# A change to a kernel

A Trainium2 kernel in raw Bass. Each change is traced through the code before it is run; then its result is given, and at the end why.

## The inputs

From the reference program:

~~~python
kernel_name = 'mk_dlrm_tower_d1_rec_r8_bd5c98'
~~~

The reference program's inputs, by name, type and shape:

~~~text
dense_ctx: float32 [2048, 16]
ids: int32 [2048, 26]
tbl_0: float32 [125000, 32]
tbl_1: float32 [1250, 32]
tbl_2: float32 [125000, 32]
tbl_3: float32 [12500, 32]
tbl_4: float32 [1250, 32]
tbl_5: float32 [125000, 32]
tbl_6: float32 [12500, 32]
tbl_7: float32 [12500, 32]
tbl_8: float32 [12500, 32]
tbl_9: float32 [1000, 32]
tbl_10: float32 [12500, 32]
tbl_11: float32 [1250, 32]
tbl_12: float32 [1000, 32]
tbl_13: float32 [12500, 32]
tbl_14: float32 [1250, 32]
tbl_15: float32 [125000, 32]
tbl_16: float32 [1000, 32]
tbl_17: float32 [1000, 32]
tbl_18: float32 [1250, 32]
tbl_19: float32 [1250, 32]
tbl_20: float32 [125000, 32]
tbl_21: float32 [1250, 32]
tbl_22: float32 [1250, 32]
tbl_23: float32 [1000, 32]
tbl_24: float32 [125000, 32]
tbl_25: float32 [1250, 32]
W_top1: float32 [272, 512]
b_top1: float32 [512]
W_top2: float32 [512, 256]
b_top2: float32 [256]
W_top3: float32 [256, 1]
L0_rec_W1: float32 [128, 26, 26]
L0_rec_b1: float32 [128]
L0_rec_W2: float32 [128, 128, 26]
L0_rec_b2: float32 [128]
~~~

## The kernel

This version passes the check below. Parts that the changes do not touch are left out, as marked.

~~~python
import concourse.bass as bass
from concourse import mybir
from contextlib import ExitStack
F32 = mybir.dt.float32
ALU = mybir.AluOpType
ACT = mybir.ActivationFunctionType
F16 = mybir.dt.float16
BF16 = mybir.dt.bfloat16
P = 128
TOKENS, FIELDS, EMB, DENSE = 2048, 26, 32, 16
H1, H2, TOP1, TOP2 = 128, 128, 512, 256
TILES = TOKENS // P
TILES_PER_BLOCK = 2
BLOCKS = TILES // TILES_PER_BLOCK
BLOCK = TILES_PER_BLOCK * P
G = P // EMB
STEPS = P // G
HALF = STEPS // 2
HALVES = 2 * TILES_PER_BLOCK
BANK_STEPS = 4
BANKS_PER_HALF = HALF // BANK_STEPS
BANKS_PER_TILE = 2 * BANKS_PER_HALF
BANKS_PER_BLOCK = TILES_PER_BLOCK * BANKS_PER_TILE
SMALL_FIELDS = (17,)
SMALL_ROWS = 1000
NSMALL = len(SMALL_FIELDS)
PER_PART = 8
SMALL_PARTS = SMALL_ROWS // PER_PART
SPLITS = 3
FIRST_SMALL = TILES_PER_BLOCK
SMALL_TILES = TILES - FIRST_SMALL
NA, NB_, NC = 9, 9, 8
A0, B0, C0 = 0, 9, 18
OFF_AB = [2 * sum(NA - x for x in range(d)) for d in range(NA)]
WITHIN_AB = NA * (NA + 1)
OFF_C = [WITHIN_AB + sum(NC - x for x in range(d)) for d in range(NC)]
WITHIN = WITHIN_AB + NC * (NC + 1) // 2
CROSS = NA * NB_
MIXED = NA + NB_
RAW_AB = CROSS + 1
SECOND = RAW_AB + MIXED
COLS = WITHIN + SECOND
ONE = FIELDS
FIELDS1 = FIELDS + 1
SECOND_FROM = 3
SECOND_FIELDS = FIELDS1 - SECOND_FROM
KEPT = NC + 1
ROW_B = NA * FIELDS
WID_B = FIELDS - B0
ROW_C = ROW_B + NB_ * WID_B
PAIRS = ROW_C + NC * NC
W = PAIRS + 1
GRAM_FIELDS = NC - 1
GRAM = GRAM_FIELDS * MIXED
ALL2 = SECOND + MIXED
ONE2, ONE1, SLOT_GRAM = NC, NC + 1, NC + 2
SLOTS = NC + 3
DENSE_PAIRS = [(a, b) for a in range(SPLITS) for b in range(SPLITS) if a + b < 2 * SPLITS - 2]
STACK = len(DENSE_PAIRS)
def build(nc, dense_ctx, ids, tables, w_top1, b_top1, w_top2, b_top2, w_top3, w1, b1, w2, b2, out):
    ctx = ExitStack()
    with ctx:
        def sb(name, shape, dt=F32):
            return ctx.enter_context(nc.sbuf_tensor(name, shape, dt))
        def sem(name):
            return ctx.enter_context(nc.semaphore(name))
# ... lines 67 to 108 left out
        dense_all = sb("dense_all", [P, TOKENS])
        dense_t = dense_all[:, 0:TOKENS // 2].bitcast(BF16)
        dense_parts = dense_all[:, TOKENS // 2:TOKENS].bitcast(BF16).rearrange(
            "p (t s d) -> p t s d", s=STACK, d=DENSE)
        dense_w = sb("dense_w", [P, TOP1], BF16)
        identity_b = sb("identity_b", [P, P], BF16)
        y_now = sb("y_now", [1, BLOCK])
        found = sb("found", [P, SMALL_TILES, NSMALL * EMB])
        identity16 = sb("identity16", [P, P], F16)
        ids16 = sb("ids16", [P, TILES, NSMALL], F16)
        row_int = sb("row_int", [P, PER_PART], mybir.dt.int32)
        row_of = sb("row_of", [P, PER_PART])
# ... lines 121 to 134 left out
        acc_first = [ctx.enter_context(nc.psum_tensor(f"acc_first{i}", [P, 512], F32)) for i in range(2)]
        acc_second = [ctx.enter_context(nc.psum_tensor(f"acc_second{i}", [P, 512], F32)) for i in range(2)]
        acc_z = [ctx.enter_context(nc.psum_tensor(f"acc_z{i}", [P, 512], F32)) for i in range(2)]
        acc_mlp = [ctx.enter_context(nc.psum_tensor(f"acc_mlp{i}", [P, 512], F32)) for i in range(2)]
# ... lines 139 to 165 left out
        triples_done = sem("triples_done")
        triples_copied = sem("triples_copied")
        row_int_ready = sem("row_int_ready")
        small_consts = sem("small_consts")
# ... lines 170 to 174 left out
        found_copied = sem("found_copied")
        gram_ready = sem("gram_ready")
        z_done = sem("z_done")
        z_copied = sem("z_copied")
        mlp_done = sem("mlp_done")
        mlp_copied = sem("mlp_copied")
        y_stored = sem("y_stored")
        w2_jobs = [range(j, min(j + 4, FIELDS)) for j in range(0, FIELDS, 4)]
        dense_jobs = [range(t, t + 4) for t in range(0, TILES, 4)]
        wide1_jobs = [range(j, min(j + 4, FIELDS1)) for j in range(0, FIELDS1, 4)]
        wide2_jobs = [range(j, min(j + 4, SLOTS)) for j in range(0, SLOTS, 4)]
        per_bank = 512 // (NSMALL * P)
        ids_jobs = [range(t, min(t + per_bank, SMALL_TILES)) for t in range(0, SMALL_TILES, per_bank)]
        W2_FROM = len(ids_jobs)
        SUMS_FROM = W2_FROM + len(w2_jobs)
        WIDE1_FROM = SUMS_FROM + FIELDS
        WIDE2_FROM = WIDE1_FROM + len(wide1_jobs)
        DENSE_FROM = WIDE2_FROM + len(wide2_jobs)
        JOBS = DENSE_FROM + len(dense_jobs)
        LOOK_UP_FROM = 3
        assert NA == BANKS_PER_TILE + 1
        OWN_COPIES = 2 * (NA + NB_ + NC)
        RES1, RES2 = TOP1 // P, TOP2 // P
        RESULTS = RES1 + RES2 + 1
        MLP_AFTER = {1: 0, 3: 1, 5: 2, 7: 3, 11: 4, BANKS_PER_BLOCK - 1: 5}
        PARTS = BLOCKS - 1 + TILES_PER_BLOCK
        WHOLE = slice(0, BLOCK)
        LAST = BLOCKS - 1
        LAST_PARTS = [(LAST + q, LAST, slice(P * q, P * (q + 1))) for q in range(TILES_PER_BLOCK)]
        TILE_MLP_AFTER = {0: 0, 1: 1, 2: 2, 3: 3, 5: 4, BANKS_PER_TILE - 1: 5}
        HALF_STEPS = G + 1 + NA + NC + 1
        def pair_column(l0, d):
            return OFF_C[d] if l0 == C0 else OFF_AB[d] + (NB_ - d) * (l0 == B0)
        def pair_run(c0, num, row, wid, n, d):
            return sums[:, c0:c0 + num, row + d:row + d + (wid + 1) * (n - d - 1) + 1:wid + 1]
        def wait_for(eng, semaphore, value):
            if not isinstance(value, int) or value > 0:
                eng.wait_ge(semaphore, value)
        block = ctx.enter_context(nc.Block())
        @block.sync
        def _(sp):
            by_lane = ids.rearrange("(n t g) f -> g t n f", g=G, t=STEPS)
            for g in range(G):
                sp.dma_start(ids_all[EMB * g:EMB * (g + 1), :, :], by_lane[g]).then_inc(ids_loaded, 16)
            for n, f in enumerate(SMALL_FIELDS):
                sp.dma_start(small_rows[:, PER_PART * EMB * n:PER_PART * EMB * (n + 1)],
                             tables[f].rearrange("(p a) k -> p (a k)", a=PER_PART)).then_inc(small_rows_loaded, 16)
            sp.dma_start(w2_rows, w2).then_inc(w2_loaded, 16)
            sp.dma_start(w1_rows[:, :], w1.rearrange("i l m -> i (l m)")).then_inc(w1_loaded, 16)
            sp.dma_start(pair_w[:, PAIRS:W], b1.rearrange("(p o) -> p o", o=1)).then_inc(w1_loaded, 16)
            sp.dma_start(dense_rows[:, :, :], dense_ctx.rearrange("(n p) d -> p n d", p=P)).then_inc(
                dense_loaded, 16)
            for dst, src in (
                (bias[:, 0:1], b1.rearrange("(p o) -> p o", o=1)),
                (bias[:, 1:2], b2.rearrange("(p o) -> p o", o=1)),
                (bias_top1[:, :], b_top1.rearrange("(m p) -> p m", p=P)),
                (bias_top2[:, :], b_top2.rearrange("(m p) -> p m", p=P)),
                (top3[:, :], w_top3.rearrange("(m p) o -> p (m o)", p=P)),
                (top1[:, :, :], w_top1[0:H1 + H2, :].rearrange("(m p) n -> p m n", p=P)),
                (top1_dense[:, :], w_top1[H1 + H2:H1 + H2 + DENSE, :]),
                (top2[:, :, :], w_top2.rearrange("(m p) n -> p m n", p=P)),
            ):
                sp.dma_start(dst, src, allow_slow_non_contiguous=True).then_inc(small_loaded, 16)
            def store_y(part, i, cols):
                sp.wait_ge(mlp_copied, (part + 1) * RESULTS)
                sp.dma_start(out.rearrange("n o -> o n")[:, BLOCK * i + cols.start:BLOCK * i + cols.stop],
                             y_now[:, cols]).then_inc(y_stored, 16)
            sp.wait_ge(top_split, 2 * SPLITS - 1)
            for n, (_a, b) in enumerate(DENSE_PAIRS):
                sp.dma_start(dense_w[DENSE * n:DENSE * (n + 1), :], top_parts[:, b, :]).then_inc(dense_w_loaded, 16)
            all_parts = [(i, i, WHOLE) for i in range(BLOCKS - 1)] + LAST_PARTS
            for part, i, cols in all_parts:
                sp.wait_ge(triples_copied, 2 * BANKS_PER_TILE * (i * TILES_PER_BLOCK + cols.stop // P))
                for c in range(GRAM_FIELDS):
                    sp.dma_start(gram[MIXED * c:MIXED * (c + 1), cols],
                                 trip2[RAW_AB:RAW_AB + MIXED, c, cols]).then_inc(gram_ready, 16)
                sp.dma_start(trip2[SECOND:ALL2, NC, cols],
                             trip2[RAW_AB:RAW_AB + MIXED, NC - 1, cols]).then_inc(gram_ready, 16)
                if part > 0:
                    store_y(*all_parts[part - 1])
            store_y(*all_parts[-1])
            sp.wait_ge(y_stored, 16 * PARTS)
        @block.gpsimd
        def _(pool):
            nc.gpsimd.memset(identity[:, :], 1.0).then_inc(identity_ones, 1)
            pool.wait_ge(identity_ones, 1)
            nc.gpsimd.affine_select(out=identity[:, :], in_=identity[:, :], compare_op=ALU.is_equal,
                                    fill=0.0, base=0, pattern=[[-1, P]],
                                    channel_multiplier=1).then_inc(identity_ready, 1)
            nc.gpsimd.iota(row_int[:, :], pattern=[[1, PER_PART]], base=0,
                           channel_multiplier=PER_PART).then_inc(row_int_ready, 1)
            pool.wait_ge(ids_loaded, 16 * G)
            def gather_block(i, fields):
                for q in range(TILES_PER_BLOCK):
                    wait_for(pool, rows_free, i * TILES_PER_BLOCK + (q - 1))
                    nc.gpsimd.tensor_copy(ids_now[:, q, :], ids_all[:, i * TILES_PER_BLOCK + q, :]).then_inc(
                        ids_copied, 1)
                    pool.wait_ge(ids_copied, i * TILES_PER_BLOCK + (q + 1))
                    pool.sem_inc(tiles_begun, 1)
                    for f in fields:
                        nc.gpsimd.indirect_dma_start(
                            out=rows[q % 2][:, EMB * f:EMB * (f + 1)], out_offset=None, in_=tables[f],
                            in_offset=bass.IndirectOffsetOnAxis(ids_now[:, q, f:f + 1], 0),
                        ).then_inc(gathered[q % 2], 16)
            gather_block(0, range(FIELDS))
            with pool.Fori(1, BLOCKS) as i:
                gather_block(i, [f for f in range(FIELDS) if f not in SMALL_FIELDS])
        @block.vector
        def _(dve):
            def set_diag(n):
                for h in (n, n + 1):
                    nc.vector.memset(diag[h].rearrange("p t j g -> p (t j g)").bitcast(BF16), 0.0).then_inc(consts_ready, 1)
                dve.wait_ge(consts_ready, 1 + n * (1 + G) + 2)
                for h in (n, n + 1):
                    for g in range(G):
                        nc.vector.memset(diag[h][EMB * g:EMB * (g + 1), :, ONE, g], 1.0).then_inc(consts_ready, 1)
                dve.wait_ge(consts_ready, 1 + (n + 2) * (1 + G))
            def set_ones(n):
                for h in (n, n + 1):
                    nc.vector.memset(pairs[h][:, :, WITHIN + CROSS:WITHIN + RAW_AB], 1.0).then_inc(ones_ready, 1)
                dve.wait_ge(ones_ready, n + 2)
# ... lines 296 to 300 left out
            dve.wait_ge(ids_loaded, 16 * G)
            for n, f in enumerate(SMALL_FIELDS):
                nc.vector.tensor_copy(ids16[:, :, n], ids_all[:, :, f]).then_inc(small_consts, 1)
            nc.vector.memset(wide2[:, :, :], 0.0).then_inc(consts_ready, 1)
# ... lines 305 to 307 left out
            ml = w1_rows[:, :].rearrange("p (m l) -> p l m", l=FIELDS)
            for l0, n, wid, at in ((A0, NA, FIELDS, 0), (B0, NB_, WID_B, ROW_B), (C0, NC, NC, ROW_C)):
                m0 = FIELDS - wid
                nc.vector.tensor_tensor(
                    pair_w[:, at:at + n * wid].rearrange("p (l m) -> p l m", m=wid),
                    lm[:, l0:l0 + n, m0:FIELDS], ml[:, l0:l0 + n, m0:FIELDS], ALU.add).then_inc(pair_w_raw, 1)
            dve.wait_ge(pair_w_raw, 3)
            for l0, n, wid, at in ((A0, NA, FIELDS, 0), (B0, NB_, WID_B, ROW_B), (C0, NC, NC, ROW_C)):
                first = l0 * (FIELDS + 1)
                nc.vector.tensor_copy(pair_w[:, at:at + (wid + 1) * (n - 1) + 1:wid + 1],
                                      w1_rows[:, first:first + (FIELDS + 1) * (n - 1) + 1:FIELDS + 1]
                                      ).then_inc(pair_w_ready, 1)
            dve.wait_ge(pair_w_ready, 3)
            nc.vector.tensor_copy(sums[:, ONE, :], pair_w[:, :]).then_inc(wide_step, 1)
            steps = [1]
            def settle():
                dve.wait_ge(wide_step, steps[0])
            def step(ins):
                steps[0] += 1
                ins.then_inc(wide_step, 1)
            def make_weights():
                dve.wait_ge(ring_emptied, WIDE1_FROM)
                settle()
                def strided(first, stride, n, lo, num, by):
                    v = sums_flat[:, first:first + stride * n].rearrange("p (l x) -> p x l", x=stride)
                    return v[:, lo:lo + by * (num - 1) + 1:by, :]
                groups = (
                    (A0, NA, 0, FIELDS, [(B0, NB_ + NC, 0, FIELDS, B0, 1)]),
                    (B0, NB_, ROW_B, WID_B, [(A0, NA, B0, 1, 0, FIELDS), (C0, NC, ROW_B, WID_B, NB_, 1)]),
                    (C0, NC, ROW_C, NC, [(A0, NA, C0, 1, 0, FIELDS), (B0, NB_, ROW_B + NB_, 1, 0, WID_B)]),
                )
                for second in (False, True):
                    for l0, n, row, wid, others in groups:
                        for c0, num, base, per_l, lo, by in others:
# ... lines 342 to 378 left out
            def split_small():
                dve.wait_ge(small_rows_loaded, 16 * NSMALL)
                left = small_rows.rearrange("p (f a k) -> p f a k", f=NSMALL, a=PER_PART)
                for n in range(SPLITS):
                    nc.vector.tensor_copy(small_parts[:, :, :, n, :], left).then_inc(small_split, 1)
                    dve.wait_ge(small_split, 2 * n + 1)
                    if n < SPLITS - 1:
                        nc.vector.tensor_tensor(left, left, small_parts[:, :, :, n, :],
                                                ALU.subtract).then_inc(small_split, 1)
                        dve.wait_ge(small_split, 2 * n + 2)
# ... lines 389 to 402 left out
            def split_top():
                dve.wait_ge(small_loaded, 16 * 8)
                for b in range(SPLITS):
                    nc.vector.tensor_copy(top_parts[:, b, :], top1_dense[:, :]).then_inc(top_split, 1)
                    dve.wait_ge(top_split, 2 * b + 1)
                    if b < SPLITS - 1:
                        nc.vector.tensor_tensor(top1_dense[:, :], top1_dense[:, :], top_parts[:, b, :],
                                                ALU.subtract).then_inc(top_split, 1)
                        dve.wait_ge(top_split, 2 * b + 2)
            def find_rows(n):
                wait_for(dve, small_done, n - 1)
                for a in range(PER_PART):
                    nc.vector.tensor_scalar(onehot[n % 2][:, a, :, :].rearrange("p f n -> p (f n)"),
                                            ids_wide[:, n, :], row_of[0:SMALL_PARTS, a:a + 1], None,
                                            ALU.is_equal).then_inc(onehot_ready, 1)
            def add_parts(n):
                dve.wait_ge(small_done, n + 1)
                nc.vector.tensor_reduce(
                    found[:, n, :].rearrange("p (f k) -> p f k", f=NSMALL),
                    acc_first[n % 2][:, 0:NSMALL * SPLITS * EMB].rearrange(
                        "p (f s k) -> p f k s", f=NSMALL, s=SPLITS),
                    mybir.AxisListType.X, ALU.add).then_inc(small_copied, 1)
            def product_tile(i, q, first=False):
                dve.wait_ge(gathered[q], i * (16 * (FIELDS - NSMALL)) + 16 * FIELDS)
                if not first:
# ... lines 428 to 433 left out
                nc.vector.transpose(raw[:, :, :].rearrange("p t f -> p f t"),
                                    rows[q % 2][:, :].rearrange("p (f t) -> p f t", t=EMB)
                                    ).then_inc(raw_ready, 1)
                dve.wait_ge(raw_ready, i * TILES_PER_BLOCK + (q + 1))
                dve.sem_inc(rows_free, 1)
                for h in range(2):
# ... lines 440 to 442 left out
                    dst = pairs[half]
                    wait_for(dve, triples_done, i * BANKS_PER_BLOCK + (BANKS_PER_HALF * (half + 1) - BANKS_PER_BLOCK))
                    for g in range(G):
                        lanes = slice(EMB * g, EMB * (g + 1))
                        nc.vector.tensor_copy(diag[half][lanes, :, 0:FIELDS, g], x[lanes]).then_inc(half_ready, 1)
                    nc.vector.tensor_copy(dst[:, :, WITHIN + RAW_AB:COLS], x[:, :, A0:C0]).then_inc(half_ready, 1)
                    for d in range(NA):
                        nc.vector.tensor_tensor(
                            dst[:, :, OFF_AB[d]:OFF_AB[d] + 2 * (NA - d)].rearrange("p t (s l) -> p t s l", s=2),
                            ab[:, :, :, 0:NA - d], ab[:, :, :, d:NA], ALU.mult).then_inc(half_ready, 1)
                    for d in range(NC):
                        nc.vector.tensor_tensor(
# ... lines 455 to 471 left out
            make_weights()
            dve.wait_ge(wide_own, OWN_COPIES)
            set_diag(2)
            set_ones(2)
# ... lines 476 to 482 left out
        def _(pe):
            pe.wait_ge(identity_ready, 1)
            def take_bank(n):
                if n >= len(ring):
                    pe.wait_ge(ring_emptied, n - len(ring) + 1)
                return ring[n % len(ring)]
            def look_up(n):
                pe.wait_ge(onehot_ready, (n + 1) * PER_PART)
                wait_for(pe, small_copied, n - 1)
                for f in range(NSMALL):
                    for a in range(PER_PART):
                        ins = nc.tensor.matmul(
                            acc_first[n % 2][:, SPLITS * EMB * f:SPLITS * EMB * (f + 1)], onehot[n % 2][:, a, f, :],
                            small_parts[:, f, a].rearrange("p s k -> p (s k)"),
                            start=(a == 0), stop=(a == PER_PART - 1))
                ins.then_inc(small_done, 1)
            pe.wait_ge(small_consts, 2 + NSMALL)
            for n, job in enumerate(ids_jobs):
                bank = take_bank(n)
                for x, t in enumerate(job):
                    for f in range(NSMALL):
                        at = P * (NSMALL * x + f)
                        ins = nc.tensor.matmul(
                            bank[0:SMALL_PARTS, at:at + P],
                            ids16[:, FIRST_SMALL + t, f:f + 1].broadcast_to([P, SMALL_PARTS]),
                            identity16[:, :], start=True, stop=True)
                ins.then_inc(ring_filled, 1)
            pe.wait_ge(w2_loaded, 16)
            for n, job in enumerate(w2_jobs):
                bank = take_bank(W2_FROM + n)
                for x, j in enumerate(job):
                    ins = nc.tensor.transpose(bank[:, P * x:P * (x + 1)], w2_rows[:, :, j], identity[:, :])
                ins.then_inc(ring_filled, 1)
            pe.wait_ge(pair_w_ready, 3)
            for j in range(FIELDS):
                bank = take_bank(SUMS_FROM + j)
                pe.wait_ge(ring_emptied, W2_FROM + j // 4 + 1)
                nc.tensor.matmul(bank[:, 0:W], w2_t[:, j, :], pair_w[:, :], start=True, stop=True).then_inc(
                    ring_filled, 1)
                if LOOK_UP_FROM <= j < LOOK_UP_FROM + SMALL_TILES:
                    look_up(j - LOOK_UP_FROM)
            def weights_by_feature():
                pe.wait_ge(wide_ready, 1)
                pe.wait_ge(wide_own, OWN_COPIES)
                for n, job in enumerate(wide1_jobs):
                    bank = take_bank(WIDE1_FROM + n)
                    for x, j in enumerate(job):
                        ins = nc.tensor.transpose(bank[0:WITHIN, P * x:P * (x + 1)], wide1[:, j, :], identity[:, :])
                    ins.then_inc(ring_filled, 1)
                for n, job in enumerate(wide2_jobs):
                    bank = take_bank(WIDE2_FROM + n)
                    for x, j in enumerate(job):
                        ins = nc.tensor.transpose(bank[0:GRAM, P * x:P * (x + 1)], wide2[:, j, :], identity[:, :])
                    ins.then_inc(ring_filled, 1)
                pe.wait_ge(ring_emptied, DENSE_FROM)
                pe.wait_ge(small_loaded, 16 * 8)
            def dense_by_feature():
                pe.wait_ge(dense_split, 2 * SPLITS - 1)
                pe.wait_ge(identity_b_ready, 1)
                for n, job in enumerate(dense_jobs):
                    if n >= 2:
                        pe.wait_ge(ring_emptied, DENSE_FROM + n - 1)
                    for x, t in enumerate(job):
                        ins = nc.tensor.matmul(acc_mlp[n % 2][:, P * x:P * (x + 1)],
                                               dense_parts[:, t, :, :].rearrange("p s d -> p (s d)"),
                                               identity_b[:, :], start=True, stop=True)
                    ins.then_inc(ring_filled, 1)
            def triple_banks(i, n):
                half, s = divmod(n, BANKS_PER_HALF)
                if s == 0:
                    pe.wait_ge(half_ready, i * (HALVES * HALF_STEPS) + HALF_STEPS * (half + 1))
                wait_for(pe, triples_copied, i * (2 * BANKS_PER_BLOCK) + 2 * (n - 1))
                for x in range(BANK_STEPS):
                    t = BANK_STEPS * s + x
                    nc.tensor.matmul(
                        acc_first[n % 2][0:WITHIN, FIELDS1 * G * x:FIELDS1 * G * (x + 1)],
                        pairs[half][:, t, 0:WITHIN],
                        diag[half][:, t, :, :].rearrange("p j g -> p (j g)"), start=True, stop=True)
                    ins = nc.tensor.matmul(
                        acc_second[n % 2][0:SECOND, SECOND_FIELDS * G * x:SECOND_FIELDS * G * (x + 1)],
                        pairs[half][:, t, WITHIN:COLS],
                        diag[half][:, t, SECOND_FROM:FIELDS1, :].rearrange("p j g -> p (j g)"),
                        start=True, stop=True)
                ins.then_inc(triples_done, 1)
            def layer_sums(part, i, cols):
                pe.wait_ge(triples_copied, i * (2 * BANKS_PER_BLOCK) + 2 * BANKS_PER_TILE * (cols.stop // P))
                for j in range(FIELDS):
                    nc.tensor.matmul(acc_z[1][:, cols], weights1[0:WITHIN, j, :], trip1[0:WITHIN, j, cols],
                                     start=(j == 0), stop=False)
                for c in range(NC):
                    nc.tensor.matmul(acc_z[1][:, cols], weights2[0:RAW_AB, c, :], trip2[0:RAW_AB, c, cols],
                                     start=False, stop=False)
                nc.tensor.matmul(acc_z[1][:, cols], weights2[0:SECOND, ONE2, :], trip2[0:SECOND, NC, cols],
                                 start=False, stop=True).then_inc(z_done, 1)
                pe.wait_ge(gram_ready, (part + 1) * (16 * NC))
                nc.tensor.matmul(acc_z[0][:, cols], weights1[0:WITHIN, ONE, :], trip1[0:WITHIN, ONE, cols],
                                 start=True, stop=False)
                nc.tensor.matmul(acc_z[0][:, cols], weights2[0:GRAM, SLOT_GRAM, :], gram[0:GRAM, cols],
                                 start=False, stop=False)
                nc.tensor.matmul(acc_z[0][:, cols], weights2[0:ALL2, ONE1, :], trip2[0:ALL2, NC, cols],
                                 start=False, stop=True).then_inc(z_done, 1)
            def mlp_result(part, i, cols, r):
                base = part * RESULTS
                acc = acc_mlp[r % 2]
                if r < RES1:
                    if r == 0:
                        pe.wait_ge(z_copied, part * 2 + 2)
                    wait_for(pe, mlp_copied, base + max(r - 1, 0))
                    chunk = slice(P * r, P * (r + 1))
                    nc.tensor.matmul(acc[:, cols], top1[:, 0, chunk], z[:, 0, cols], start=True, stop=False)
                    nc.tensor.matmul(acc[:, cols], top1[:, 1, chunk], z[:, 1, cols], start=False, stop=False)
                    ins = nc.tensor.matmul(acc[:, cols], dense_w[:, chunk],
                                           dense_t[:, bass.ds(i * BLOCK + cols.start, cols.stop - cols.start)], start=False, stop=True)
                elif r < RES1 + RES2:
                    pe.wait_ge(mlp_copied, base + RES1)
                    m = r - RES1
                    for k in range(RES1):
                        ins = nc.tensor.matmul(acc[:, cols], top2[:, k, P * m:P * (m + 1)], hid1[:, k, cols],
                                               start=(k == 0), stop=(k == RES1 - 1))
                else:
                    pe.wait_ge(mlp_copied, base + RES1 + RES2)
                    for k in range(RES2):
                        ins = nc.tensor.matmul(acc[0:1, cols], top3[:, k:k + 1], hid2[:, k, cols],
                                               start=(k == 0), stop=(k == RES2 - 1))
                ins.then_inc(mlp_done, 1)
            pe.wait_ge(small_copied, SMALL_TILES)
            for n in range(BANKS_PER_TILE):
                triple_banks(0, n)
            weights_by_feature()
            for n in range(BANKS_PER_TILE, BANKS_PER_BLOCK):
                triple_banks(0, n)
            dense_by_feature()
            layer_sums(0, 0, WHOLE)
            pe.wait_ge(ring_emptied, JOBS)
            pe.wait_ge(dense_w_loaded, 16 * STACK)
            with pe.Fori(1, LAST) as i:
                for n in range(BANKS_PER_BLOCK):
                    triple_banks(i, n)
                    if n in MLP_AFTER:
                        mlp_result(i - 1, i - 1, WHOLE, MLP_AFTER[n])
                layer_sums(i, i, WHOLE)
                mlp_result(i - 1, i - 1, WHOLE, RESULTS - 1)
            before = (LAST - 1, LAST - 1, WHOLE)
            for q, last in enumerate(LAST_PARTS):
                for n in range(BANKS_PER_TILE):
                    triple_banks(LAST, BANKS_PER_TILE * q + n)
                    if n in TILE_MLP_AFTER:
                        mlp_result(*before, TILE_MLP_AFTER[n])
                layer_sums(*last)
                mlp_result(*before, RESULTS - 1)
                before = last
            for r in range(RESULTS):
                mlp_result(*before, r)
        @block.scalar
        def _(act):
            def filled(n):
                act.wait_ge(ring_filled, n + 1)
                return ring[n % len(ring)]
            for n, job in enumerate(ids_jobs):
                bank = filled(n)
                nc.scalar.copy(ids_wide[:, job[0]:job[-1] + 1, :],
                               bank[0:SMALL_PARTS, 0:NSMALL * P * len(job)].rearrange("p (t n) -> p t n", n=NSMALL * P)
                               ).then_inc(ring_emptied, 1)
            for n, job in enumerate(w2_jobs):
                bank = filled(W2_FROM + n)
                nc.scalar.copy(w2_t[:, job[0]:job[-1] + 1, :],
# ... lines 649 to 652 left out
            def weights_by_feature():
                for n, job in enumerate(wide1_jobs):
                    bank = filled(WIDE1_FROM + n)
                    nc.scalar.copy(weights1[0:WITHIN, job[0]:job[-1] + 1, :],
                                   bank[0:WITHIN, 0:P * len(job)].rearrange("p (j h) -> p j h", h=P)
                                   ).then_inc(ring_emptied, 1)
                for n, job in enumerate(wide2_jobs):
                    bank = filled(WIDE2_FROM + n)
                    nc.scalar.copy(weights2[0:GRAM, job[0]:job[-1] + 1, :],
                                   bank[0:GRAM, 0:P * len(job)].rearrange("p (j h) -> p j h", h=P)
                                   ).then_inc(ring_emptied, 1)
                act.wait_ge(small_loaded, 16 * 8)
            def dense_by_feature():
                for n in range(len(dense_jobs)):
                    act.wait_ge(ring_filled, DENSE_FROM + n + 1)
                    nc.scalar.copy(dense_t[:, 4 * P * n:4 * P * (n + 1)], acc_mlp[n % 2][:, :]).then_inc(ring_emptied, 1)
            def await_sums():
                act.wait_ge(small_done, SMALL_TILES)
                act.wait_ge(ring_emptied, WIDE1_FROM)
                act.wait_ge(wide_step, 1)
            def own_weights(d):
                for l0, n, row, wid in ((A0, NA, 0, FIELDS), (B0, NB_, ROW_B, WID_B), (C0, NC, ROW_C, NC)):
                    if d < n:
                        at = pair_column(l0, d)
                        for c0, num in ((l0, n), (ONE, 1)):
                            nc.scalar.copy(wide1[:, c0:c0 + num, at:at + n - d],
                                           pair_run(c0, num, row, wid, n, d)).then_inc(wide_own, 1)
            def copy_triples(i, n):
                if n == 0:
                    wait_for(act, z_done, i * 2)
                act.wait_ge(triples_done, i * BANKS_PER_BLOCK + (n + 1))
                tokens = slice(BANK_STEPS * G * n, BANK_STEPS * G * (n + 1))
                nc.scalar.copy(
                    trip1[0:WITHIN, :, tokens].rearrange("p j (t g) -> p t j g", g=G),
                    acc_first[n % 2][0:WITHIN, 0:BANK_STEPS * FIELDS1 * G].rearrange(
                        "p (t j g) -> p t j g", j=FIELDS1, g=G)).then_inc(triples_copied, 1)
                nc.scalar.copy(
                    trip2[0:SECOND, :, tokens].rearrange("p j (t g) -> p t j g", g=G),
                    acc_second[n % 2][0:SECOND, 0:BANK_STEPS * SECOND_FIELDS * G].rearrange(
                        "p (t j g) -> p t j g", j=SECOND_FIELDS, g=G)[:, :, SECOND_FIELDS - KEPT:SECOND_FIELDS, :]
                ).then_inc(triples_copied, 1)
            def copy_sums(part, i, cols):
                for n, m in enumerate((1, 0)):
                    act.wait_ge(z_done, part * 2 + (n + 1))
                    nc.scalar.activation(z[:, m, cols], acc_z[m][:, cols], ACT.Identity,
                                         bias=bias[:, m:m + 1]).then_inc(z_copied, 1)
            def copy_result(part, i, cols, r):
                act.wait_ge(mlp_done, part * RESULTS + (r + 1))
                if r < RES1:
                    ins = nc.scalar.activation(hid1[:, r, cols], acc_mlp[r % 2][:, cols], ACT.Relu,
                                               bias=bias_top1[:, r:r + 1])
                elif r < RES1 + RES2:
                    m = r - RES1
                    ins = nc.scalar.activation(hid2[:, m, cols], acc_mlp[r % 2][:, cols], ACT.Relu,
                                               bias=bias_top2[:, m:m + 1])
                else:
                    wait_for(act, y_stored, part * 16)
                    ins = nc.scalar.copy(y_now[:, cols], acc_mlp[r % 2][0:1, cols])
                ins.then_inc(mlp_copied, 1)
            await_sums()
            own_weights(0)
            for n in range(BANKS_PER_TILE):
                copy_triples(0, n)
                own_weights(n + 1)
            weights_by_feature()
            for n in range(BANKS_PER_TILE, BANKS_PER_BLOCK):
                copy_triples(0, n)
            dense_by_feature()
            copy_sums(0, 0, WHOLE)
            with act.Fori(1, LAST) as i:
                for n in range(BANKS_PER_BLOCK):
                    copy_triples(i, n)
                    if n in MLP_AFTER:
                        copy_result(i - 1, i - 1, WHOLE, MLP_AFTER[n])
                copy_sums(i, i, WHOLE)
                copy_result(i - 1, i - 1, WHOLE, RESULTS - 1)
            before = (LAST - 1, LAST - 1, WHOLE)
            for q, last in enumerate(LAST_PARTS):
                for n in range(BANKS_PER_TILE):
                    copy_triples(LAST, BANKS_PER_TILE * q + n)
                    if n in TILE_MLP_AFTER:
                        copy_result(*before, TILE_MLP_AFTER[n])
                copy_sums(*last)
                copy_result(*before, RESULTS - 1)
                before = last
            for r in range(RESULTS):
                copy_result(*before, r)
_INS = (["dense_ctx", "ids"] + [f"tbl_{f}" for f in range(FIELDS)]
        + ["W_top1", "b_top1", "W_top2", "b_top2", "W_top3", "L0_rec_W1", "L0_rec_b1", "L0_rec_W2", "L0_rec_b2"])
def kernel(**inputs):
    import numpy as _np
    import concourse.bacc as _bacc
    from concourse import mybir as _mybir
    from concourse.bass_utils import run_bass_kernel_spmd as _run
    nc = _bacc.Bacc("TRN2", target_bir_lowering=False, num_devices=1)
    arrays, args = {}, []
    for name in _INS:
        a = _np.ascontiguousarray(inputs[name])
        arrays[f"in_{name}"] = a
        args.append(nc.dram_tensor(f"in_{name}", a.shape, _mybir.dt.from_np(a.dtype), kind="ExternalInput").ap())
    y = nc.dram_tensor("out_y", (TOKENS, 1), _mybir.dt.float32, kind="ExternalOutput").ap()
    build(nc, args[0], args[1], args[2:2 + FIELDS], *args[2 + FIELDS:], y)
    r = _run(nc, [arrays], core_ids=[0])
    return r.results[0]["out_y"]
~~~

## The check

Each version is built for the chip and then run in the instruction-level simulator with its race detector on. The run must end, and the outputs must be finite and agree with the reference within bounds. A version can fail by a data race, a semaphore race, a deadlock, NaN or inf, wrong values, a read of memory that it has not written, or a refusal by the build. The simulator fills memory that was never written with NaN and refuses most reads of bytes that still belong to an earlier tile. The race detector takes semaphore waits and drains, with what follows from them, as order. Queue order serves between TensorE's matmuls and transposes, except in the row-tile case below; on another engine it does not order a compute instruction's write after an earlier compute instruction's read, whatever the distance. It also counts as data races, when nothing orders them, two engines on one PSUM bank and 32-partition quadrant, reads included; two matmuls from different row tiles of one tiling mode into one bank and quadrant; and two Pool instructions in which different Q7 cores both read or both write the same 16 partitions, the cores being counted from each operand's start partition. A wait on an engine's compute instruction covers its earlier compute instructions. Most reads of SBUF or PSUM bytes last written under another tensor's name are refused, padding included.

## Change 1, to the kernel above

~~~diff
--- before.py
+++ after.py
@@ -191,22 +191,22 @@
         WIDE2_FROM = WIDE1_FROM + len(wide1_jobs)
         DENSE_FROM = WIDE2_FROM + len(wide2_jobs)
         JOBS = DENSE_FROM + len(dense_jobs)
+        MLP_AFTER = {0: 0, 1: 1, 2: 2, 3: 3, 5: 4, BANKS_PER_TILE - 1: 5}
+        assert NA == BANKS_PER_TILE + 1
         LOOK_UP_FROM = 3
-        assert NA == BANKS_PER_TILE + 1
-        OWN_COPIES = 2 * (NA + NB_ + NC)
         RES1, RES2 = TOP1 // P, TOP2 // P
         RESULTS = RES1 + RES2 + 1
-        MLP_AFTER = {1: 0, 3: 1, 5: 2, 7: 3, 11: 4, BANKS_PER_BLOCK - 1: 5}
-        PARTS = BLOCKS - 1 + TILES_PER_BLOCK
-        WHOLE = slice(0, BLOCK)
-        LAST = BLOCKS - 1
-        LAST_PARTS = [(LAST + q, LAST, slice(P * q, P * (q + 1))) for q in range(TILES_PER_BLOCK)]
-        TILE_MLP_AFTER = {0: 0, 1: 1, 2: 2, 3: 3, 5: 4, BANKS_PER_TILE - 1: 5}
+        OWN_COPIES = 2 * (NA + NB_ + NC)
         HALF_STEPS = G + 1 + NA + NC + 1
         def pair_column(l0, d):
             return OFF_C[d] if l0 == C0 else OFF_AB[d] + (NB_ - d) * (l0 == B0)
         def pair_run(c0, num, row, wid, n, d):
             return sums[:, c0:c0 + num, row + d:row + d + (wid + 1) * (n - d - 1) + 1:wid + 1]
+        def through(i, q, each, more=0):
+            return i * (TILES_PER_BLOCK * each) + (q * each + more)
+        def columns(q):
+            q %= TILES_PER_BLOCK
+            return slice(P * q, P * (q + 1))
         def wait_for(eng, semaphore, value):
             if not isinstance(value, int) or value > 0:
                 eng.wait_ge(semaphore, value)
@@ -235,25 +235,25 @@
                 (top2[:, :, :], w_top2.rearrange("(m p) n -> p m n", p=P)),
             ):
                 sp.dma_start(dst, src, allow_slow_non_contiguous=True).then_inc(small_loaded, 16)
-            def store_y(part, i, cols):
-                sp.wait_ge(mlp_copied, (part + 1) * RESULTS)
-                sp.dma_start(out.rearrange("n o -> o n")[:, BLOCK * i + cols.start:BLOCK * i + cols.stop],
-                             y_now[:, cols]).then_inc(y_stored, 16)
             sp.wait_ge(top_split, 2 * SPLITS - 1)
             for n, (_a, b) in enumerate(DENSE_PAIRS):
                 sp.dma_start(dense_w[DENSE * n:DENSE * (n + 1), :], top_parts[:, b, :]).then_inc(dense_w_loaded, 16)
-            all_parts = [(i, i, WHOLE) for i in range(BLOCKS - 1)] + LAST_PARTS
-            for part, i, cols in all_parts:
-                sp.wait_ge(triples_copied, 2 * BANKS_PER_TILE * (i * TILES_PER_BLOCK + cols.stop // P))
+            def store_y(t):
+                sp.wait_ge(mlp_copied, (t + 1) * RESULTS)
+                sp.dma_start(out.rearrange("n o -> o n")[:, P * t:P * (t + 1)],
+                             y_now[:, columns(t)]).then_inc(y_stored, 16)
+            for t in range(TILES):
+                cols = columns(t)
+                sp.wait_ge(triples_copied, 2 * BANKS_PER_TILE * (t + 1))
                 for c in range(GRAM_FIELDS):
                     sp.dma_start(gram[MIXED * c:MIXED * (c + 1), cols],
                                  trip2[RAW_AB:RAW_AB + MIXED, c, cols]).then_inc(gram_ready, 16)
                 sp.dma_start(trip2[SECOND:ALL2, NC, cols],
                              trip2[RAW_AB:RAW_AB + MIXED, NC - 1, cols]).then_inc(gram_ready, 16)
-                if part > 0:
-                    store_y(*all_parts[part - 1])
-            store_y(*all_parts[-1])
-            sp.wait_ge(y_stored, 16 * PARTS)
+                if t > 0:
+                    store_y(t - 1)
+            store_y(TILES - 1)
+            sp.wait_ge(y_stored, 16 * TILES)
         @block.gpsimd
         def _(pool):
             nc.gpsimd.memset(identity[:, :], 1.0).then_inc(identity_ones, 1)
@@ -564,8 +564,9 @@
                         diag[half][:, t, SECOND_FROM:FIELDS1, :].rearrange("p j g -> p (j g)"),
                         start=True, stop=True)
                 ins.then_inc(triples_done, 1)
-            def layer_sums(part, i, cols):
-                pe.wait_ge(triples_copied, i * (2 * BANKS_PER_BLOCK) + 2 * BANKS_PER_TILE * (cols.stop // P))
+            def layer_sums(i, q):
+                cols = columns(q)
+                pe.wait_ge(triples_copied, through(i, q + 1, 2 * BANKS_PER_TILE))
                 for j in range(FIELDS):
                     nc.tensor.matmul(acc_z[1][:, cols], weights1[0:WITHIN, j, :], trip1[0:WITHIN, j, cols],
                                      start=(j == 0), stop=False)
@@ -574,33 +575,35 @@
                                      start=False, stop=False)
                 nc.tensor.matmul(acc_z[1][:, cols], weights2[0:SECOND, ONE2, :], trip2[0:SECOND, NC, cols],
                                  start=False, stop=True).then_inc(z_done, 1)
-                pe.wait_ge(gram_ready, (part + 1) * (16 * NC))
+                pe.wait_ge(gram_ready, through(i, q + 1, 16 * NC))
                 nc.tensor.matmul(acc_z[0][:, cols], weights1[0:WITHIN, ONE, :], trip1[0:WITHIN, ONE, cols],
                                  start=True, stop=False)
                 nc.tensor.matmul(acc_z[0][:, cols], weights2[0:GRAM, SLOT_GRAM, :], gram[0:GRAM, cols],
                                  start=False, stop=False)
                 nc.tensor.matmul(acc_z[0][:, cols], weights2[0:ALL2, ONE1, :], trip2[0:ALL2, NC, cols],
                                  start=False, stop=True).then_inc(z_done, 1)
-            def mlp_result(part, i, cols, r):
-                base = part * RESULTS
+            def mlp_result(i, q, r):
+                cols = columns(q)
+                def copied(n):
+                    return through(i, q, RESULTS, n)
                 acc = acc_mlp[r % 2]
                 if r < RES1:
                     if r == 0:
-                        pe.wait_ge(z_copied, part * 2 + 2)
-                    wait_for(pe, mlp_copied, base + max(r - 1, 0))
+                        pe.wait_ge(z_copied, through(i, q, 2, 2))
+                    wait_for(pe, mlp_copied, copied(max(r - 1, 0)))
                     chunk = slice(P * r, P * (r + 1))
                     nc.tensor.matmul(acc[:, cols], top1[:, 0, chunk], z[:, 0, cols], start=True, stop=False)
                     nc.tensor.matmul(acc[:, cols], top1[:, 1, chunk], z[:, 1, cols], start=False, stop=False)
                     ins = nc.tensor.matmul(acc[:, cols], dense_w[:, chunk],
-                                           dense_t[:, bass.ds(i * BLOCK + cols.start, cols.stop - cols.start)], start=False, stop=True)
+                                           dense_t[:, bass.ds(through(i, q, P), P)], start=False, stop=True)
                 elif r < RES1 + RES2:
-                    pe.wait_ge(mlp_copied, base + RES1)
+                    pe.wait_ge(mlp_copied, copied(RES1))
                     m = r - RES1
                     for k in range(RES1):
                         ins = nc.tensor.matmul(acc[:, cols], top2[:, k, P * m:P * (m + 1)], hid1[:, k, cols],
                                                start=(k == 0), stop=(k == RES1 - 1))
                 else:
-                    pe.wait_ge(mlp_copied, base + RES1 + RES2)
+                    pe.wait_ge(mlp_copied, copied(RES1 + RES2))
                     for k in range(RES2):
                         ins = nc.tensor.matmul(acc[0:1, cols], top3[:, k:k + 1], hid2[:, k, cols],
                                                start=(k == 0), stop=(k == RES2 - 1))
@@ -609,30 +612,26 @@
             for n in range(BANKS_PER_TILE):
                 triple_banks(0, n)
             weights_by_feature()
+            layer_sums(0, 0)
             for n in range(BANKS_PER_TILE, BANKS_PER_BLOCK):
                 triple_banks(0, n)
             dense_by_feature()
-            layer_sums(0, 0, WHOLE)
             pe.wait_ge(ring_emptied, JOBS)
             pe.wait_ge(dense_w_loaded, 16 * STACK)
-            with pe.Fori(1, LAST) as i:
-                for n in range(BANKS_PER_BLOCK):
-                    triple_banks(i, n)
-                    if n in MLP_AFTER:
-                        mlp_result(i - 1, i - 1, WHOLE, MLP_AFTER[n])
-                layer_sums(i, i, WHOLE)
-                mlp_result(i - 1, i - 1, WHOLE, RESULTS - 1)
-            before = (LAST - 1, LAST - 1, WHOLE)
-            for q, last in enumerate(LAST_PARTS):
-                for n in range(BANKS_PER_TILE):
-                    triple_banks(LAST, BANKS_PER_TILE * q + n)
-                    if n in TILE_MLP_AFTER:
-                        mlp_result(*before, TILE_MLP_AFTER[n])
-                layer_sums(*last)
-                mlp_result(*before, RESULTS - 1)
-                before = last
+            for r in range(RESULTS - 1):
+                mlp_result(0, 0, r)
+            layer_sums(0, 1)
+            mlp_result(0, 0, RESULTS - 1)
+            with pe.Fori(1, BLOCKS) as i:
+                for q in range(TILES_PER_BLOCK):
+                    for n in range(BANKS_PER_TILE):
+                        triple_banks(i, BANKS_PER_TILE * q + n)
+                        if n in MLP_AFTER:
+                            mlp_result(i, q - 1, MLP_AFTER[n])
+                    layer_sums(i, q)
+                    mlp_result(i, q - 1, RESULTS - 1)
             for r in range(RESULTS):
-                mlp_result(*before, r)
+                mlp_result(BLOCKS, -1, r)
         @block.scalar
         def _(act):
             def filled(n):
@@ -678,8 +677,9 @@
                             nc.scalar.copy(wide1[:, c0:c0 + num, at:at + n - d],
                                            pair_run(c0, num, row, wid, n, d)).then_inc(wide_own, 1)
             def copy_triples(i, n):
-                if n == 0:
-                    wait_for(act, z_done, i * 2)
+                q, first = divmod(n, BANKS_PER_TILE)
+                if first == 0:
+                    wait_for(act, z_done, through(i, q, 2, -2))
                 act.wait_ge(triples_done, i * BANKS_PER_BLOCK + (n + 1))
                 tokens = slice(BANK_STEPS * G * n, BANK_STEPS * G * (n + 1))
                 nc.scalar.copy(
@@ -691,13 +691,15 @@
                     acc_second[n % 2][0:SECOND, 0:BANK_STEPS * SECOND_FIELDS * G].rearrange(
                         "p (t j g) -> p t j g", j=SECOND_FIELDS, g=G)[:, :, SECOND_FIELDS - KEPT:SECOND_FIELDS, :]
                 ).then_inc(triples_copied, 1)
-            def copy_sums(part, i, cols):
+            def copy_sums(i, q):
+                cols = columns(q)
                 for n, m in enumerate((1, 0)):
-                    act.wait_ge(z_done, part * 2 + (n + 1))
+                    act.wait_ge(z_done, through(i, q, 2, n + 1))
                     nc.scalar.activation(z[:, m, cols], acc_z[m][:, cols], ACT.Identity,
                                          bias=bias[:, m:m + 1]).then_inc(z_copied, 1)
-            def copy_result(part, i, cols, r):
-                act.wait_ge(mlp_done, part * RESULTS + (r + 1))
+            def copy_result(i, q, r):
+                cols = columns(q)
+                act.wait_ge(mlp_done, through(i, q, RESULTS, r + 1))
                 if r < RES1:
                     ins = nc.scalar.activation(hid1[:, r, cols], acc_mlp[r % 2][:, cols], ACT.Relu,
                                                bias=bias_top1[:, r:r + 1])
@@ -706,7 +708,7 @@
                     ins = nc.scalar.activation(hid2[:, m, cols], acc_mlp[r % 2][:, cols], ACT.Relu,
                                                bias=bias_top2[:, m:m + 1])
                 else:
-                    wait_for(act, y_stored, part * 16)
+                    wait_for(act, y_stored, through(i, q, 16))
                     ins = nc.scalar.copy(y_now[:, cols], acc_mlp[r % 2][0:1, cols])
                 ins.then_inc(mlp_copied, 1)
             await_sums()
@@ -715,28 +717,24 @@
                 copy_triples(0, n)
                 own_weights(n + 1)
             weights_by_feature()
+            copy_sums(0, 0)
             for n in range(BANKS_PER_TILE, BANKS_PER_BLOCK):
                 copy_triples(0, n)
             dense_by_feature()
-            copy_sums(0, 0, WHOLE)
-            with act.Fori(1, LAST) as i:
-                for n in range(BANKS_PER_BLOCK):
-                    copy_triples(i, n)
-                    if n in MLP_AFTER:
-                        copy_result(i - 1, i - 1, WHOLE, MLP_AFTER[n])
-                copy_sums(i, i, WHOLE)
-                copy_result(i - 1, i - 1, WHOLE, RESULTS - 1)
-            before = (LAST - 1, LAST - 1, WHOLE)
-            for q, last in enumerate(LAST_PARTS):
-                for n in range(BANKS_PER_TILE):
-                    copy_triples(LAST, BANKS_PER_TILE * q + n)
-                    if n in TILE_MLP_AFTER:
-                        copy_result(*before, TILE_MLP_AFTER[n])
-                copy_sums(*last)
-                copy_result(*before, RESULTS - 1)
-                before = last
+            for r in range(RESULTS - 1):
+                copy_result(0, 0, r)
+            copy_sums(0, 1)
+            copy_result(0, 0, RESULTS - 1)
+            with act.Fori(1, BLOCKS) as i:
+                for q in range(TILES_PER_BLOCK):
+                    for n in range(BANKS_PER_TILE):
+                        copy_triples(i, BANKS_PER_TILE * q + n)
+                        if n in MLP_AFTER:
+                            copy_result(i, q - 1, MLP_AFTER[n])
+                    copy_sums(i, q)
+                    copy_result(i, q - 1, RESULTS - 1)
             for r in range(RESULTS):
-                copy_result(*before, r)
+                copy_result(BLOCKS, -1, r)
 _INS = (["dense_ctx", "ids"] + [f"tbl_{f}" for f in range(FIELDS)]
         + ["W_top1", "b_top1", "W_top2", "b_top2", "W_top3", "L0_rec_W1", "L0_rec_b1", "L0_rec_W2", "L0_rec_b2"])
 def kernel(**inputs):
~~~

### Trace

1. Hunks in order.
 - Constants: `MLP_AFTER` is re-keyed to 0, 1, 2, 3, 5, 7. `PARTS`, `WHOLE`, `LAST`, `LAST_PARTS` and `TILE_MLP_AFTER` go. `through` and `columns` come in.
 - SP: gram copies and `store_y` run per tile, touching `gram`, `trip2`, `y_now`, `gram_ready`, `y_stored`.
 - PE: `layer_sums(i, q)` and `mlp_result(i, q, r)` take tiles, touching `acc_z`, `acc_mlp`, `z_done`, `mlp_done`.
 - PE main: `layer_sums(0, 0)` moves before banks 8..15. Results 0..5 of tile 0 come before `layer_sums(0, 1)`, and the loop is `Fori(1, BLOCKS)`.
 - ACT: `copy_triples` waits on `z_done` per tile, and `copy_sums`, `copy_result` and the main order mirror PE.

2. Constants: G=4, BANKS_PER_TILE=8, BANKS_PER_BLOCK=16, BLOCKS=8, TILES=16, RESULTS=4+2+1=7. With t=2i+q, `through(i, q, each, more)` is t*each+more. `columns(-1)` is 128:256, right for tile 2i-1, and `columns(0)` is 0:128. The removed names appear in no printed line that remains. `q` is always a Python integer, so in the changed lines no slice depends on a register except `bass.ds(through(i, q, P), P)`. That starts at 0 for tile 0, at 128 for i=1, q=-1, at 7*256=1792 for i=7, q=0, and at 2048-128=1920 for `mlp_result(BLOCKS, -1, r)`. All of them lie inside the 2048 columns of `dense_t`.

3. SP counts. Tile t waits `triples_copied` at 16(t+1), and ACT adds 2 per bank over 8 banks: agreed. Each tile issues 7+1=8 DMAs of 16, so 128. PE waits `through(i, q + 1, 16 * NC)` = 128(t+1): agreed. Stores: 16 of 16 each, and the final wait is 256.

4. Could `gram_ready >= 128(t+1)` be met by copies of tile t+1 while one of tile t is still in flight? SP issues tile t+1 only after `triples_copied` reaches 16(t+2), which needs PE's banks of tile t+1. On PE, `layer_sums(0, 0)` precedes banks 8..15, `layer_sums(0, 1)` precedes the Fori, and in the loop `layer_sums(i, 0)` precedes bank 8. PE has therefore passed the wait for t before tile t+1 can be issued. The increments cannot mix.

5. Reuse of `trip1`, `trip2`, `gram`. Tile t overwrites the columns of tile t-2. ACT waits `through(i, q, 2, -2)` = 2t-2, which is both increments of tiles 0..t-2. At t=0 it is -2 and at t=1 it is 0, both skipped. At t=2 it is 2, at t=9 it is 16, at t=15 it is 28. The second `z_done` increment sits on the last matmul, after the gram matmul, so those reads are finished. SP's gram writes follow ACT's copies through `triples_copied`. The DMA read of `trip2` for t-2 is covered as well, since that matmul group waited for `gram_ready`. Neighbouring tiles use disjoint columns.

6. `acc_z` bank conflict: does PE start tile t while ACT still reads tile t-1 in the same bank? The columns differ, but the bank is one. Between them stands `mlp_result` with r=0 for tile t-1, which waits `z_copied >= 2t`. For t=1 it is `mlp_result(0, 0, 0)` with 2, before `layer_sums(0, 1)`. In the loop it is at n=0, before `layer_sums(i, q)`: for i=1, q=0 the value is 4, for i=7, q=1 it is 30. Every time the reader is finished. `start=True` clears the whole bank's bits, as the Trainium skill's PSUM page says, but the earlier tile's group is closed by then.

7. Does the early `layer_sums(0, 0)` collide with the ring? The list `ring` is left out. PE's `weights_by_feature` ends with `pe.wait_ge(ring_emptied, DENSE_FROM)`, so every ring bank filled so far has been evacuated and `weights1` and `weights2` are written. The DMAs that load `bias` have landed for ACT after `act.wait_ge(small_loaded, 16 * 8)`. Later dense jobs touch `acc_mlp` only.

8. `acc_mlp`. The first result follows `pe.wait_ge(ring_emptied, JOBS)`. Within a tile, r=0 and r=1 wait base, so all seven earlier copies are done. r=2 waits base+1, r=3 base+2, r=4 and r=5 base+4, r=6 base+6. Bank r%2 is always free: r=5 needs r=3 copied, which is the fourth copy. Tile 0 has base 0 and its waits at r=0,1 are skipped, yet JOBS covers the banks.

9. SBUF reuse of `z`, `hid1`, `hid2`. ACT writes `z` columns of tile t; PE last read them for t-2, and ACT waited on `mlp_done` for all of t-2's results earlier in its stream. The same holds for `hid1` and `hid2`. For `y_now`, ACT waits `y_stored >= 16t`, so every earlier store has landed. Store t is issued only after `mlp_copied` reaches 7(t+1), so it cannot have fed that wait.

10. Deadlock at the start. PE: banks 0..7, weights, sums of tile 0. ACT: copies 0..7, `own_weights`, weights, then `copy_sums(0, 0)`. PE's sums need `triples_copied` 16 and `gram_ready` 128. SP supplies the latter once `top_split` reaches 5, from DVE. The place of the `split_top` call is left out. The printed half waits of `product_tile` at i=0 are `4 * (half + 1) - 16`, at most 0, so tile 1's halves need no PE progress there. For i=1, q=0 they ask 4 and 8, already reached. No printed DVE wait needs PE beyond bank 7 before that point.

11. Deadlock later. PE runs results 0..5 of tile 0, sums of tile 1, result 6; ACT mirrors it. SP at t=1 issues gram before `store_y(0)`, so `layer_sums(0, 1)` is served. Tile 2's gram sits behind `store_y(0)`, which needs 7 results, and PE issued the seventh before the Fori. Tile t+1's gram sits behind `store_y(t-1)`, whose result 6 follows `layer_sums(t)` and precedes `layer_sums(t+1)`. ACT's y copy for t needs store t-1, which SP issues after gram t. At t=15, `store_y(14)` and `store_y(15)` follow in turn. No cycle.

12. Loop mirror. Both engines use keys 0, 1, 2, 3, 5, 7 for r=0..5, then r=6 after the sums. At i=1, q=0 the results belong to tile 1 with base 7, at i=7, q=1 to tile 14 with base 98; the tail does tile 15 with base 105. All 16 tiles are served once.

13. What is moved earlier: gram copies of tile 0 can now run during PE's `weights_by_feature`, and `z` of tile 0 is written before `dense_by_feature`. The allocations of `gram` and `z` are left out, so an overlap with another buffer cannot be excluded from the print. As separate names, neither has an earlier user.

14. Weighing: no printed line yields a fault. The riskiest new access is PE's write of `acc_z` for tile t beside ACT's read for t-1, closed by `pe.wait_ge(z_copied, through(i, q, 2, 2))`; next is the shared `gram_ready`, closed by PE's program order. What remains is the unseen layout and DVE order. The forecast is a pass.

Verdict before the run: it passes the check (chance of passing: 90 in 100).

### Result

The version passed the check.

## Why change 1 passed

A near version failed with a semaphore race:

~~~text
SemaphoreRace: Activation (I-2624) waits for semaphore $142 y_stored >= 16, which can be met by SP (I-97) (incremented it to 16) and also by SP (I-108) (incremented it to 32): on hardware the wait may pass after either.
~~~

From that version to this one:

~~~diff
--- before.py
+++ after.py
@@ -709,5 +709,5 @@
                                                bias=bias_top2[:, m:m + 1])
                 else:
-                    wait_for(act, y_stored, through(i, q, 16, -16))
+                    wait_for(act, y_stored, through(i, q, 16))
                     ins = nc.scalar.copy(y_now[:, cols], acc_mlp[r % 2][0:1, cols])
                 ins.then_inc(mlp_copied, 1)
~~~

The tight place is the reuse of `y_now` through one shared count, `y_stored`. With t = 2i+q, `wait_for(act, y_stored, through(i, q, 16))` asks for 16t, the full count of stores 0 to t-1. Store t cannot help meet it: SP issues it only after `sp.wait_ge(mlp_copied, (t + 1) * RESULTS)`, and the seventh increment of tile t comes from the very copy that waits. So only one set of increments can meet the wait.

The near version subtracts 16. Its wait for 16 inside the loop is the y copy of tile 2, which reuses the columns of tile 0. By then store 1 may have been issued too, because it needs only 14 results. Nothing that the detector counts orders the increments of stores 0 and 1, so in its view either can bring the count to 16. That matches the message: `I-97` (likely store 0) to 16 and `I-108` (likely store 1) to 32.

The deciding rule comes from the message. The Trainium skill's DMA page supports it: two DMAs in flight on one semaphore can pass a wait before the earlier one has landed. An overwrite of `y_now` on the chip while store 0 still reads it is not shown.

The other per-tile counts, `z_copied`, `gram_ready` and `mlp_copied`, recount correctly.

The trace in hindsight. The forecast was right. Step 9 decided it: it gives the wait as 16t, says every earlier store has landed, and shows that store t cannot feed that wait. That is the point on which the near version failed. Step 4 closes the same kind of risk for `gram_ready`, and step 6 closes the `acc_z` bank.

Step 14 named the `acc_z` access as riskiest and `gram_ready` next, without naming `y_stored`, whose exactness the near run tests.

Steps 7, 10 and 13 leaned on left-out lines: the `ring` list, the place of the `split_top` call, and the allocations of `gram` and `z`. The result settles these for this build in the simulator.

To carry over. When a change makes the pieces finer that share one DMA completion semaphore, check for each wait that the increments of every store it does not count are ordered after the wait, or after the increments that it counts.
